# A change to a kernel

A Trainium2 kernel in Tile for eight cores. Each change is traced through the code before it is run; then its result is given, and at the end why.

## The inputs

From the reference program:

~~~python
kernel_name = 'mk_perceiver_d1_seqx_r4_670a15'
~~~

The reference program's inputs, by name, type and shape, before any split over the cores:

~~~text
x: bfloat16 [4, 256, 256]
ctx_1024: bfloat16 [4, 4096, 256]
L0_xattn_w1_w: bfloat16 [256, 256]
L0_xattn_w1_b: bfloat16 [256]
L0_xattn_w2_w: bfloat16 [256, 512]
L0_xattn_w2_b: bfloat16 [256]
L0_attn_q_w: bfloat16 [256, 256]
L0_attn_q_b: bfloat16 [256]
L0_attn_k_w: bfloat16 [256, 256]
L0_attn_k_b: bfloat16 [256]
L0_attn_v_w: bfloat16 [256, 256]
L0_attn_v_b: bfloat16 [256]
L0_attn_o_w: bfloat16 [256, 256]
L0_attn_o_b: bfloat16 [256]
L0_ffn_gate_w: bfloat16 [8, 256]
L0_ffn_wg: bfloat16 [8, 1024, 256]
L0_ffn_wu: bfloat16 [8, 1024, 256]
L0_ffn_wd: bfloat16 [8, 256, 1024]
~~~

## The kernel

This version passes the check below. Parts that the changes do not touch are left out, as marked.

~~~python
import ml_dtypes
import numpy as np
from concourse import bass, mybir
from concourse.replica_groups import get_hbm_peer
BF = mybir.dt.bfloat16
F32 = mybir.dt.float32
I32 = mybir.dt.int32
ACTF = mybir.ActivationFunctionType
OP = mybir.AluOpType
AX = mybir.AxisListType
GROUPS = [list(range(8))]
NEG = -1.0e30
CAP = 64
# ... lines 14 to 16 left out
        "x": (pair, None, None),
        "ctx_1024": (pair, "hbm", None),
    }
def kernel(tc, ins, outs):
    nc = tc.nc
    PE = nc.tensor
    V = nc.vector
    A = nc.scalar
    G = nc.gpsimd
    ident_np = np.eye(128, dtype=np.float32)
    tri_np = np.triu(np.ones((128, 128), np.float32), 1)
    iota_np = np.tile(np.arange(1, 129, dtype=np.float32)[None, :], (128, 1))
    parity = (np.arange(128) // 16) % 2
    par_np = np.stack([1 - parity, parity], axis=1).astype(np.float32)
    const_np = np.concatenate([ident_np, tri_np, iota_np, par_np], axis=1).astype(ml_dtypes.bfloat16)
    q = np.arange(128) % 64
    blk = np.arange(128) // 64
    k = np.arange(128)
    ok = (k[None, :] >= q[:, None]) & (k[None, :] <= q[:, None] + 64)
    first = ok & ((blk[:, None] == 1) | (k[None, :] >= 64))
    mask_np = np.where(np.stack([first, ok]), 0.0, NEG).astype(ml_dtypes.bfloat16)
    const_d = nc.inline_tensor(const_np, name="const_tab")
    mask_d = nc.inline_tensor(mask_np, name="mask_tab")
    with (
        tc.tile_pool(name="sb", bufs=1) as sb,
        tc.tile_pool(name="wk", bufs=2) as wk,
        tc.tile_pool(name="pT", bufs=1, space=bass.MemoryType.PSUM) as pT,
    ):
        def T(shape, dt, name):
            return sb.tile(shape, dt, name=name)
        ring = {"lo": 0, "hi": 2}
        def bank(i, name):
            return pT.tile([128, 512], F32, name=name, tag=f"b{i}")
        def ps2(name="s"):
            ring["lo"] = (ring["lo"] + 1) % 4
            return bank((ring["lo"] + 3) % 4, name)
        def ps(name="m"):
            ring["hi"] = (ring["hi"] + 1) % 4
            return bank(4 + (ring["hi"] + 3) % 4, name)
        def pt(name="t"):
            return ps(name)[:].bitcast(BF)
        wgT = T([128, 2, 1024], BF, "wgT")
        wuT = T([128, 2, 1024], BF, "wuT")
        wdT = T([128, 8, 256], BF, "wdT")
        cst = T([128, 386], BF, "cst")
        x_bf = T([128, 2, 256], BF, "x_bf")
        ctx = T([128, 16, 256], BF, "ctx")
        w1T = T([128, 2, 256], BF, "w1T")
        ctxT = T([128, 2, 2048], BF, "ctxT")
        w2T = T([128, 4, 256], BF, "w2T")
        wT = {nm: T([128, 2, 256], BF, "wT_" + nm) for nm in ("q", "k", "v", "o")}
        mask = T([128, 128], BF, "mask")
        wgn = T([128, 8, 256], BF, "wgn")
        wun = T([128, 8, 256], BF, "wun")
        wdn = T([128, 2, 1024], BF, "wdn")
        wsrc = {nm: ins[f"L0_ffn_{nm}"] for nm in ("wg", "wu", "wd")}
        xin = ins["x"][0]
        csrc = ins["ctx_1024"][0]
        cnat = csrc.rearrange("(n p) d -> p n d", p=128)
        def expert_view(nm, e):
            return wsrc[nm][bass.ds(e, 1), :, :].rearrange("a (n p) d -> p (a n) d", p=128)
        with tc.manual_schedule(engines={mybir.EngineType.SP, mybir.EngineType.Activation}):
            nc.sync.dma_start_transpose(out=w1T[:], in_=ins["L0_xattn_w1_w"][:, :])
            apid = A.partition_id()
            ahalf = apid % 2
            A.dma_start(out=x_bf[:, 1, :], in_=xin[bass.ds(128 - ahalf * 128, 128), :])
            A.dma_start(out=x_bf[:, 0, :], in_=xin[bass.ds(ahalf * 128, 128), :])
            pid = nc.sync.partition_id()
            half = pid % 2
            for i in range(2):
                nc.sync.dma_start_transpose(out=ctxT[:, :, 1024 * i : 1024 * i + 1024], in_=csrc[1024 * i : 1024 * i + 1024, :])
            for i in range(2):
                nc.sync.dma_start(out=ctx[:, 8 * i : 8 * i + 8, :], in_=cnat[:, 8 * i : 8 * i + 8, :])
            nc.sync.dma_start_transpose(out=w2T[:], in_=ins["L0_xattn_w2_w"][:, :])
            for nm in ("q", "k", "v", "o"):
                nc.sync.dma_start_transpose(out=wT[nm][:], in_=ins[f"L0_attn_{nm}_w"][:, :])
            nc.sync.dma_start(out=mask[:], in_=mask_d[bass.ds(half, 1), :, :].rearrange("a p k -> (a p) k"))
            for nm, dst in (("wg", wgn), ("wu", wun), ("wd", wdn)):
                nc.sync.dma_start(out=dst[:], in_=expert_view(nm, pid))
            A.preload_act_table_set("natural_log_exp_and_others")
# ... lines 97 to 111 stand in the diff
        ones = T([128, 128], BF, "ones")
        V.memset(ones[:], 1.0)
        one = ones[0:1, :]
        zero = T([128, 512], BF, "zero")
        V.memset(zero[:], 0.0)
        epsb = T([128, 1], F32, "epsb")
# ... lines 118 to 125 stand in the diff
            st = wk.tile([128, 6], F32, name="st" + nm)
            mv = wk.tile([128, 2], F32, name="mv" + nm)
            rs = wk.tile([128, 1], F32, name="rs" + nm)
            V.bn_stats(out=st[:], in_=src)
            V.bn_aggr(out=mv[:], in_=st[:])
            A.activation(rs[:], mv[:, 1:2], ACTF.Ln, bias=epsb[:, 0:1])
            A.activation(rs[:], rs[:], ACTF.Exp, scale=-0.5)
            return mv, rs
        def layernorm(src, dst, nm):
            mv, rs = rstd(src, nm)
            V.tensor_scalar(dst, src, mv[:, 0:1], rs[:, 0:1], OP.subtract, OP.mult)
        h1 = T([128, 2, 256], BF, "h1")
        b1c = T([128, 2], F32, "b1c")
        h1T = T([128, 2, 256], BF, "h1T")
        bfT = T([128, 2, 256], BF, "bfT")
        negm = T([128, 2, 2], F32, "negm")
        ssum = T([128, 2, 2, 2], F32, "ssum")
        negM = T([128, 2], F32, "negM")
        av = T([128, 2, 2], F32, "av")
        cv = T([128, 2, 2], F32, "cv")
        stot = T([128, 2], F32, "stot")
        rtot = T([128, 2], F32, "rtot")
        lse = T([128, 2], F32, "lse")
        zA = T([128, 130], F32, "zA")
        zB = T([128, 128], F32, "zB")
        rA = T([128, 130], F32, "rA")
        rB = T([128, 128], F32, "rB")
        zs = {1: zA[:].bitcast(BF)[:, 0:256], 0: zB[:].bitcast(BF)}
        zr = {0: rA[:].bitcast(BF)[:, 0:256], 1: rB[:].bitcast(BF)}
        units = [(1, 0), (1, 1), (0, 0), (0, 1)]
        cps, sps, pr, ptp, prT, ozp, oTt, z0 = {}, {}, {}, {}, {}, {}, {}, {}
        def s_mm(u, c):
            t, kh = units[u]
            sps[u, c] = bank(2 * (u % 2) + c, "s")
            for dc in range(2):
                k0 = 1024 * kh + 512 * c
                PE.matmul(sps[u, c][:], lhsT=bfT[:, dc, t * 128 : t * 128 + 128], rhs=ctxT[:, dc, k0 : k0 + 512], start=dc == 0, stop=dc == 1)
        cm = {}
        def s_max(u, c):
            t, kh = units[u]
            cm[u, c] = wk.tile([128, 1], F32, name=f"cm{c}")
            V.tensor_reduce(cm[u, c][:], sps[u, c][:], AX.X, OP.max, negate=True)
            if c == 1:
                V.tensor_tensor(negm[:, t, kh : kh + 1], cm[u, 0][:], cm[u, 1][:], OP.min)
        def s_exp(u, c):
            t, kh = units[u]
            pr[u, c] = wk.tile([128, 4, 128], BF, name=f"pr{c}")
            A.activation(
                pr[u, c][:].rearrange("p a b -> p (a b)"), sps[u, c][:], ACTF.Exp,
                bias=negm[:, t, kh : kh + 1], accum_out=ssum[:, t, kh, c : c + 1],
            )
        def stats_max(t):
            V.tensor_tensor(negM[:, t : t + 1], negm[:, t, 0:1], negm[:, t, 1:2], OP.min)
            A.activation(av[:, t, :], negm[:, t, :], ACTF.Exp, bias=negM[:, t : t + 1], scale=-1.0)
        def stats_sum(t):
            V.tensor_mul(ssum[:, t], av[:, t, :].unsqueeze(2).to_broadcast([128, 2, 2]), ssum[:, t])
            V.tensor_reduce(stot[:, t : t + 1], ssum[:, t].rearrange("p a b -> p (a b)"), AX.X, OP.add)
        def stats_end(t):
            A.activation(lse[:, 1 - t : 2 - t], stot[:, t : t + 1], ACTF.Ln)
            V.reciprocal(rtot[:, t : t + 1], stot[:, t : t + 1])
            V.tensor_scalar_mul(cv[:, t, :], av[:, t, :], rtot[:, t : t + 1])
            V.tensor_sub(zA[:, 129 - t : 130 - t], lse[:, 1 - t : 2 - t], negM[:, t : t + 1])
        def pt_mm(u, c):
            ptp[u, c] = bank(4 + c, "pp")[:].bitcast(BF)
            for j in range(4):
                tr(ptp[u, c][:, j * 128 : j * 128 + 128], pr[u, c][:, j, :])
        def pt_cp(u, c, op):
            prT[u, c] = wk.tile([128, 4, 128], BF, name=f"prT{c}")
            op(prT[u, c][:].rearrange("p a b -> p (a b)"), ptp[u, c][:, 0:512])
        def o_mm(u):
            t, kh = units[u]
            ozp[u] = bank(6 + u % 2, "oz")
            for dc in range(2):
# ... lines 199 to 206 stand in the diff
        def z_out(u):
            t, kh = units[u]
            if kh == 0:
                z0[t] = wk.tile([128, 256], F32, name="z0")
                A.mul(z0[t][:], ozp[u][:, 256:512], cv[:, t, 0:1])
            else:
                V.scalar_tensor_tensor(zs[t], ozp[u][:, 256:512], cv[:, t, 1:2], z0[t][:], OP.mult, OP.add)
        def send(dst, src, stream):
            with tc.collective(replica_groups=GROUPS, shared_outs=[dst[:]], sems=1, stream=stream) as cc:
                (recv,) = cc.sems
                for arm in tc.SwitchCoreId(engines=[mybir.EngineType.Pool], n=128):
                    peer = get_hbm_peer(arm.pa)
                    cc.remote_dma(
                        dst[:], src[:], remote_sem=recv, pid=peer.peer_pid,
                        routing_id=peer.peer_routing_id, dma_engine_mask=peer.peer_dma_mask,
                    )
# ... lines 223 to 230 stand in the diff
        wp = T([128, 2], F32, "wp")
        wo = T([128, 2], F32, "wo")
# ... lines 233 to 256 stand in the diff
        wgt = T([128, 8], F32, "wgt")
        wov = T([128, 8], F32, "wov")
        cntf = T([1, 1], F32, "cntf")
# ... lines 260 to 289 stand in the diff
        def make_base(t):
            basep[t] = bank(4 + t, "bs")
            PE.matmul(basep[t][:, 0:256], lhsT=one, rhs=b2r[:], start=True, stop=False)
            PE.matmul(basep[t][:, 0:256], lhsT=ident, rhs=x_bf[:, t, :], start=False, stop=False)
            for dc in range(2):
                PE.matmul(basep[t][:, 0:256], lhsT=h1T[:, dc, t * 128 : t * 128 + 128], rhs=w2T[:, dc, :], start=False, stop=False)
        DV, AC = V.tensor_copy, A.copy
# ... lines 297 to 303 stand in the diff
            hp, bp = {}, {}
            def bf_tr(t):
                hp[t] = bank(7 - t, "hp")[:].bitcast(BF)
                for dc in range(2):
                    tr(hp[t][:, dc * 128 : dc * 128 + 128], h1[:, t, dc * 128 : dc * 128 + 128])
            def bf_cp(t):
                DV(h1T[:, :, t * 128 : t * 128 + 128], hp[t][:, 0:256].rearrange("p (a b) -> p a b", a=2))
            def bf_mm(t):
                bp[t] = bank(5 - t, "bp")
                for kc in range(2):
                    for dc in range(2):
                        PE.matmul(bp[t][:, kc * 128 : kc * 128 + 128], lhsT=w1T[:, dc, kc * 128 : kc * 128 + 128], rhs=h1T[:, dc, t * 128 : t * 128 + 128], start=dc == 0, stop=dc == 1)
# ... lines 316 to 324 stand in the diff
            bf_tr(0)
            bf_out(1)
            bf_cp(0)
            s_mm(0, 0)
# ... lines 329 to 334 stand in the diff
            s_mm(1, 1)
            s_exp(0, 0)
            s_exp(0, 1)
            s_max(1, 0)
            s_max(1, 1)
            s_mm(2, 0)
            pt_mm(0, 0)
            s_mm(2, 1)
            pt_mm(0, 1)
            pt_cp(0, 0, DV)
            s_max(2, 0)
            s_exp(1, 0)
# ... lines 347 to 412 stand in the diff
            V.tensor_scalar_mul(dg[:, 0, :], ident, wp[:, 0:1])
            V.tensor_scalar_mul(dg[:, 1, :], ident, wo[:, 1:2])
            V.tensor_scalar_mul(dg[:, 2, :], ident, wp[:, 1:2])
            z_mm(3)
            PE.matmul(basep[0][:, 0:256], lhsT=dg[:, 0, :], rhs=zr[0], start=False, stop=True)
            PE.matmul(basep[1][:, 0:256], lhsT=dg[:, 1, :], rhs=zs[1], start=False, stop=False)
# ... lines 419 to 455 stand in the diff
                        for sq in range(2):
                            PE.matmul(
                                sb_[j][sq * 64 : sq * 64 + 64, (2 * c + e) * 128 : (2 * c + e) * 128 + 128],
                                lhsT=QT[32 * j : 32 * j + 32, c, e, sq * 64 : sq * 64 + 64],
# ... lines 460 to 559 stand in the diff
            V.tensor_reduce(den[:], wgt[:], AX.X, OP.add)
            V.reciprocal(den[:], den[:])
# ... lines 562 to 588 stand in the diff
                if ic == 3:
                    wtp = pt()
                    for c in range(4):
                        tr(wtp[:, c * 128 : c * 128 + 128], W0[:, c].rearrange("p e s -> p (e s)"))
                    A.copy(W0T[:].rearrange("p a b -> p (a b)"), wtp[:, 0:512])
        ys = T([128, 4, 256], BF, "ys")
        for c in range(4):
            p = ps()
            for ic in range(8):
                PE.matmul(p[:, 0:256], lhsT=hid[:, ic, 128 * c : 128 * c + 128], rhs=wdT[:, ic, :], start=ic == 0, stop=ic == 7)
            (V.tensor_copy if c % 2 == 0 else A.copy)(ys[:, c, :], p[:, 0:256])
        for k in range(2):
            part = ye[:, 2 * k : 2 * k + 2, :]
            with tc.collective(replica_groups=GROUPS, shared_outs=[part], sems=1, stream=f"ret{k}") as cc:
                (recv,) = cc.sems
                inc = cc.remote_dma_broadcast_einops(part, ys[:, 2 * k : 2 * k + 2, :], remote_sem=recv, rearrange="R (S p) c f -> S (R p) c f")
                cc.wait_inc(recv, inc, acquire=[part])
        cnt = nc.values_load(cnti[0:1, 0:1], engines=[eng.PE, eng.Activation, eng.DVE, eng.SP, eng.Pool], min_val=0, max_val=128)
        with tc.If(cnt > CAP):
            h3T2 = T([128, 2, 128], BF, "h3T2")
            acc = T([128, 256], F32, "acc")
            V.tensor_copy(acc[:], x2[:])
            p = pt()
            for dc in range(2):
                tr(p[:, dc * 128 : dc * 128 + 128], h3[:, dc * 128 : dc * 128 + 128])
            V.tensor_copy(h3T2[:].rearrange("p a b -> p (a b)"), p[:, 0:256])
            with tc.For_i(0, 8, 1) as e:
                raw = {}
                for nm, shape in (("wg", [128, 8, 256]), ("wu", [128, 8, 256]), ("wd", [128, 2, 1024])):
                    raw[nm] = wk.tile(shape, BF, name="raw_" + nm)
                    nc.sync.dma_start(out=raw[nm][:], in_=expert_view(nm, e))
                gt = wk.tile([128, 2, 1024], BF, name="ov_g")
                ut = wk.tile([128, 2, 1024], BF, name="ov_u")
                dt_ = wk.tile([128, 8, 256], BF, name="ov_d")
                for k in range(6):
                    expert_part(k, (raw["wg"], raw["wu"], raw["wd"]), (gt, ut, dt_), (V.tensor_copy, A.copy))
                hd_ = wk.tile([128, 8, 128], BF, name="ov_h")
                for ic in range(8):
                    pg, pu = ps("g"), ps("u")
                    for w, dst in ((gt, pg), (ut, pu)):
                        for hc in range(2):
                            PE.matmul(dst[:, 0:128], lhsT=w[:, hc, ic * 128 : ic * 128 + 128], rhs=h3T2[:, hc, :], start=hc == 0, stop=hc == 1)
                    sg = wk.tile([128, 128], BF, name="ov_s")
                    A.activation(sg[:], pg[:, 0:128], ACTF.Silu)
                    V.tensor_mul(hd_[:, ic, :], sg[:], pu[:, 0:128])
                p = ps()
                for ic in range(8):
                    PE.matmul(p[:, 0:256], lhsT=hd_[:, ic, :], rhs=dt_[:, ic, :], start=ic == 0, stop=ic == 7)
                V.scalar_tensor_tensor(acc[:], p[:, 0:256], wov[:, bass.ds(e, 1)], acc[:], OP.mult, OP.add)
            V.tensor_copy(x2[:], acc[:])
        p = ps()
        for c in range(4):
            PE.matmul(p[:, 0:256], lhsT=W0T[:, c, :], rhs=ye[:, c, :], start=c == 0, stop=c == 3)
# ... lines 642 to 651 stand in the diff
~~~

## The check

Each version is built for the chip and then run in the instruction-level simulator with its race detector on. The run must end, and the outputs must be finite and agree with the reference within bounds. A version can fail by a data race, a semaphore race, a deadlock, NaN or inf, wrong values, a read of memory that it has not written, or a refusal by the build. The simulator fills memory that was never written with NaN and refuses most reads of bytes that still belong to an earlier tile. Tile gives a tile its slot at its first write; tiles of one tag take their slots in the order in which the code first writes them, while other ready work may be reordered; a deadlock over slots is found when the kernel is built.

## Change 1, to the kernel above

~~~diff
--- before.py
+++ after.py
@@ -97,15 +97,17 @@
         G.dma_start(out=cst[:], in_=const_d[:, :])
         b1r = T([2, 128], BF, "b1r")
         G.dma_start(out=b1r[:], in_=ins["L0_xattn_w1_b"].rearrange("(n p) -> n p", p=128))
-        brow = T([6, 128], BF, "brow")
+        brow = T([8, 128], BF, "brow")
         b2r = T([1, 256], BF, "b2r")
         obr = T([1, 256], BF, "obr")
         gaten = T([8, 256], BF, "gaten")
+        wno = T([128, 2, 256], BF, "wno")
+        G.dma_start(out=gaten[:], in_=ins["L0_ffn_gate_w"][:, :])
+        for r, nm in ((0, "v"), (2, "q"), (4, "k"), (6, "o")):
+            G.dma_start(out=brow[r : r + 2, :], in_=ins[f"L0_attn_{nm}_b"].rearrange("(n p) -> n p", p=128))
         G.dma_start(out=b2r[:], in_=ins["L0_xattn_w2_b"].rearrange("(a n) -> a n", a=1))
-        for r, nm in ((0, "v"), (2, "q"), (4, "k")):
-            G.dma_start(out=brow[r : r + 2, :], in_=ins[f"L0_attn_{nm}_b"].rearrange("(n p) -> n p", p=128))
         G.dma_start(out=obr[:], in_=ins["L0_attn_o_b"].rearrange("(a n) -> a n", a=1))
-        G.dma_start(out=gaten[:], in_=ins["L0_ffn_gate_w"][:, :])
+        G.dma_start(out=wno[:], in_=ins["L0_attn_o_w"].rearrange("(n p) d -> p n d", p=128))
         ident = cst[:, 0:128]
         tri = cst[:, 128:256]
         iota = cst[:, 256:384]
@@ -118,8 +120,8 @@
         V.memset(epsb[:], 1e-5)
         def tr(dst, src):
             PE.transpose(dst, src, ident[0 : src.shape[0], 0 : src.shape[0]])
-        def warm(n, pool=ps2):
-            p = pool("warm")
+        def warm(n, b):
+            p = bank(b, "warm")
             for _ in range(n):
                 PE.matmul(p[:, 0:512], lhsT=zero[:, 0:128], rhs=zero[:], start=True, stop=True)
         def rstd(src, nm):
@@ -199,8 +201,8 @@
                 for j in range(8):
                     PE.matmul(ozp[u][:, dc * 128 : dc * 128 + 128], lhsT=ctx[:, 8 * kh + j, dc * 128 : dc * 128 + 128], rhs=prT[u, j // 4][:, j % 4, :], start=j == 0, stop=j == 7)
             oTt[u] = wk.tile([128, 2, 128], BF, name="oT")
-        def o_cp(u):
-            A.copy(oTt[u][:].rearrange("p a b -> p (a b)"), ozp[u][:, 0:256])
+        def o_cp(u, op):
+            op(oTt[u][:].rearrange("p a b -> p (a b)"), ozp[u][:, 0:256])
         def z_mm(u):
             for dc in range(2):
                 PE.matmul(ozp[u][:, 256:512], lhsT=oTt[u][:, dc, :], rhs=w2T[:, 2 + dc, :], start=dc == 0, stop=dc == 1)
@@ -223,8 +225,8 @@
                 cc.wait_inc(recv, 16, acquire=[dst[:]])
         gT = T([128, 2, 8], BF, "gT")
         pm = T([128, 2], F32, "pm")
-        bcol = T([128, 6], F32, "bcol")
-        bvb = T([128, 2], BF, "bvb")
+        bcol = T([128, 8], F32, "bcol")
+        bvb = T([128, 8], BF, "bvb")
         bqm = T([128, 2], F32, "bqm")
         obr2 = T([1, 256], BF, "obr2")
         cb = T([128, 2], F32, "cb")
@@ -233,24 +235,27 @@
         dg = T([128, 3, 128], BF, "dg")
         x1 = T([128, 2, 256], BF, "x1")
         h2 = T([128, 2, 256], BF, "h2")
-        h2T = T([128, 2, 192], BF, "h2T")
+        h2o = T([128, 2, 128], BF, "h2o")
+        h2p = T([128, 2, 64], BF, "h2p")
         QT = T([128, 2, 2, 128], BF, "QT")
         KT = T([128, 2, 192], BF, "KT")
         Va = T([128, 2, 16, 32], BF, "Va")
         G.memset(Va[:], 1.0)
         nm4 = [T([128, 4], BF, f"nm4_{j}") for j in range(4)]
-        Pw = T([128, 4, 4, 128], BF, "Pw")
-        PwT = T([128, 16, 128], BF, "PwT")
+        Pw = [T([128, 4, 128], BF, f"Pw{j}") for j in range(4)]
+        PwT = [T([128, 4, 128], BF, f"PwT{j}") for j in range(4)]
         rec = T([128, 16, 1], F32, "rec")
         att = T([128, 16, 16], BF, "att")
         attT = T([128, 2, 128], BF, "attT")
         x2 = T([128, 256], BF, "x2")
-        x2T = T([128, 2, 128], BF, "x2T")
+        x1T = T([128, 2, 128], BF, "x1T")
+        wog = T([128, 2, 2, 8], BF, "wog")
+        rowg = T([1, 2, 8], BF, "rowg")
         h3 = T([128, 256], BF, "h3")
         top = T([128, 8], F32, "top")
         sel = T([128, 8], BF, "sel")
         pos = T([128, 8], F32, "pos")
-        S0 = T([128, 8, CAP], BF, "S0")
+        S0 = [T([128, 4, CAP], BF, f"S0{i}") for i in range(2)]
         nv1 = T([128, 1], F32, "nv1")
         ew = T([128, 8], F32, "ew")
         den = T([128, 1], F32, "den")
@@ -260,30 +265,26 @@
         cnti = T([1, 1], I32, "cnti")
         W0 = T([128, 4, 8, 16], BF, "W0")
         W0T = T([128, 4, 128], BF, "W0T")
-        xs = T([128, 8, 2, CAP], BF, "xs")
-        xe = T([128, 8, 2, CAP], BF, "xe")
+        xs = [T([128, 8, CAP], BF, f"xs{i}") for i in range(2)]
+        xe = [T([128, 8, CAP], BF, f"xe{i}") for i in range(2)]
         ye = T([128, 4, 256], BF, "ye")
         allr = T([128, 8, 256], BF, "allr")
         gsum = T([8, 1], F32, "gsum")
         gcen = T([8, 256], BF, "gcen")
         gscr = T([8, 256], BF, "gscr")
-        def expert_piece(k, ops=None):
-            expert_part(k, (wgn, wun, wdn), (wgT, wuT, wdT), ops or (A.copy, A.copy))
-        eps = {}
-        def expert_half(k, h):
-            if h == 0:
-                eps[k] = ps2("eh")[:].bitcast(BF)
-            expert_part(k, (wgn, wun, wdn), (wgT, wuT, wdT), (A.copy, A.copy), eps[k], (h,))
-        def expert_part(k, raw, dst, ops, p=None, halves=(0, 1)):
+        def expert_piece(k, b, ops=None):
+            p = bank(b, "ep")[:].bitcast(BF)
+            expert_part(k, (wgn, wun, wdn), (wgT, wuT, wdT), ops or (A.copy, A.copy), p)
+        def expert_part(k, raw, dst, ops, p=None):
             if p is None:
                 p = pt("ep")
             src, out, m = raw[k // 2], dst[k // 2], k % 2
-            for i in [4 * h + n for h in halves for n in range(4)]:
+            for i in range(8):
                 if k < 4:
                     tr(p[:, i * 128 : i * 128 + 128], src[:, i, m * 128 : m * 128 + 128])
                 else:
                     tr(p[:, i * 128 : i * 128 + 128], src[:, i % 2, (4 * m + i // 2) * 128 : (4 * m + i // 2) * 128 + 128])
-            for h in halves:
+            for h in range(2):
                 view = out[:, m, 512 * h : 512 * h + 512] if k < 4 else out[:, 4 * m + 2 * h : 4 * m + 2 * h + 2, :].rearrange("p a b -> p (a b)")
                 ops[h](view, p[:, 512 * h : 512 * h + 512])
         basep = {}
@@ -297,7 +298,7 @@
         eng = mybir.EngineType
         with tc.manual_schedule(engines={eng.PE, eng.Activation, eng.DVE}):
             G.tensor_scalar(pm[:], cst[:, 384:386], 0.25, None, OP.mult)
-            warm(9)
+            warm(9, 0)
             ln = {t: rstd(x_bf[:, t, :], f"a{t}") for t in (1, 0)}
             for t in (1, 0):
                 V.tensor_scalar(h1[:, t, :], x_bf[:, t, :], ln[t][0][:, 0:1], ln[t][1][:, 0:1], OP.subtract, OP.mult)
@@ -316,9 +317,11 @@
             def bf_out(t):
                 for kc in range(2):
                     V.tensor_scalar(bfT[:, kc, t * 128 : t * 128 + 128], bp[t][:, kc * 128 : kc * 128 + 128], b1c[:, kc : kc + 1], 1.0 / 16.0, OP.add, OP.mult)
+            A.activation(gscr[:], gaten[:], ACTF.Copy, scale=-1.0 / 256.0, accum_out=gsum[:])
+            A.activation(gcen[:], gaten[:], ACTF.Identity, bias=gsum[:, 0:1])
             bf_tr(1)
             tr(hp[1][:, 512:514], b1r[:])
-            warm(1)
+            warm(1, 0)
             bf_cp(1)
             DV(b1c[:], hp[1][:, 512:514])
             bf_mm(1)
@@ -329,6 +332,13 @@
             s_mm(0, 1)
             s_max(0, 0)
             bf_mm(0)
+            gcp = bank(6, "gp")[:].bitcast(BF)
+            for dc in range(2):
+                tr(gcp[:, dc * 8 : 8 + dc * 8], gcen[:, dc * 128 : dc * 128 + 128])
+            tr(gcp[:, 16:24], brow[:])
+            A.copy(gT[:].rearrange("p a b -> p (a b)"), gcp[:, 0:16])
+            A.copy(bcol[:], gcp[:, 16:24])
+            A.copy(bvb[:], gcp[:, 16:24])
             s_max(0, 1)
             bf_out(0)
             s_mm(1, 0)
@@ -347,66 +357,56 @@
             s_exp(1, 1)
             pt_cp(0, 1, DV)
             s_max(2, 1)
-            o_mm(0)
             s_mm(3, 0)
             pt_mm(1, 0)
             s_mm(3, 1)
             pt_mm(1, 1)
+            o_mm(0)
             s_exp(2, 0)
             s_exp(2, 1)
             pt_cp(1, 0, DV)
             s_max(3, 0)
+            s_max(3, 1)
             pt_cp(1, 1, DV)
-            s_max(3, 1)
-            o_cp(0)
             stats_max(1)
+            o_cp(0, AC)
             stats_sum(1)
-            for buf in (rA[0:1, 0:1], rB[0:1, 0:1], xe[0:1, 0, 0, 0:1], ye[0:1, 0, 0:1], ye[0:1, 2, 0:1], allr[0:1, 0, 0:1], allr[64:65, 0, 0:1], allr[96:97, 0, 0:1]):
+            for buf in (rA[0:1, 0:1], rB[0:1, 0:1], xe[0][0:1, 0, 0:1], xe[1][0:1, 0, 0:1], ye[0:1, 0, 0:1], ye[0:1, 2, 0:1], allr[0:1, 0, 0:1], allr[64:65, 0, 0:1], allr[96:97, 0, 0:1]):
                 G.tensor_copy(buf, negm[0:1, 0, 1:2])
-            o_mm(1)
-            z_mm(0)
             pt_mm(2, 0)
             pt_mm(2, 1)
-            stats_end(1)
-            o_cp(1)
+            o_mm(1)
+            s_exp(3, 0)
+            s_exp(3, 1)
             pt_cp(2, 0, DV)
             pt_cp(2, 1, DV)
-            s_exp(3, 0)
-            s_exp(3, 1)
-            z_out(0)
-            z_mm(1)
-            stats_max(0)
-            z_out(1)
-            btp = bank(0, "bt")[:].bitcast(BF)
-            tr(btp[:, 0:6], brow[:])
-            A.copy(bcol[:], btp[:, 0:6])
-            A.copy(bvb[:], btp[:, 0:2])
-            A.activation(gscr[:], gaten[:], ACTF.Copy, scale=-1.0 / 256.0, accum_out=gsum[:])
-            G.tensor_scalar(gcen[:], gaten[:], gsum[:, 0:1], None, OP.add)
-            o_mm(2)
-            o_cp(2)
+            stats_end(1)
+            o_cp(1, DV)
+            z_mm(0)
             pt_mm(3, 0)
             pt_mm(3, 1)
+            z_mm(1)
+            z_out(0)
+            stats_max(0)
             pt_cp(3, 0, DV)
+            z_out(1)
+            pt_cp(3, 1, DV)
+            send(rA, zA, "pairA")
+            o_mm(2)
+            o_cp(2, AC)
             stats_sum(0)
-            pt_cp(3, 1, DV)
             stats_end(0)
-            send(rA, zA, "pairA")
+            o_mm(3)
             z_mm(2)
             z_out(2)
-            o_mm(3)
             V.tensor_scalar_mul(bqm[:], pm[:], bcol[:, 3:4])
             make_base(0)
             make_base(1)
-            qwp = bank(1, "gp")[:].bitcast(BF)
-            for dc in range(2):
-                tr(qwp[:, dc * 8 : 8 + dc * 8], gcen[:, dc * 128 : dc * 128 + 128])
             for t in range(2):
                 V.tensor_sub(cb[:, t : t + 1], zA[:, 129 - t : 130 - t], rA[:, 128 + t : 129 + t])
             V.tensor_scalar_min(cb[:], cb[:], 80.0)
             A.activation(cb[:], cb[:], ACTF.Exp)
-            o_cp(3)
-            A.copy(gT[:].rearrange("p a b -> p (a b)"), qwp[:, 0:16])
+            o_cp(3, AC)
             V.tensor_scalar_add(wp[:], cb[:], 1.0)
             V.reciprocal(wp[:], wp[:])
             V.tensor_mul(wo[:], wp[:], cb[:])
@@ -419,37 +419,44 @@
             z_out(3)
             send(rB, zB, "pairB")
             V.scalar_tensor_tensor(x1[:, 0, :], zs[0], wo[:, 0:1], basep[0][:, 0:256], OP.mult, OP.add)
-            sb_ = [ps2("sw")[:] for _ in range(4)]
+            sb_ = [bank(j, "sw")[:] for j in range(4)]
             for j in range(2):
                 PE.matmul(sb_[j], lhsT=ident, rhs=mask[:].unsqueeze(1).to_broadcast([128, 4, 128]), start=True, stop=True)
             PE.matmul(basep[1][:, 0:256], lhsT=dg[:, 2, :], rhs=zr[1], start=False, stop=True)
             for j in range(2, 4):
                 PE.matmul(sb_[j], lhsT=ident, rhs=mask[:].unsqueeze(1).to_broadcast([128, 4, 128]), start=True, stop=True)
+            expert_piece(0, 6)
             ln = {0: rstd(x1[:, 0, :], "b0"), 1: rstd(basep[1][:, 0:256], "b1")}
             V.tensor_scalar(h2[:, 0, :], x1[:, 0, :], ln[0][0][:, 0:1], ln[0][1][:, 0:1], OP.subtract, OP.mult)
+            hp = bank(7, "hp")[:].bitcast(BF)
+            for dc in range(2):
+                tr(hp[:, dc * 128 : dc * 128 + 128], h2[:, 0, dc * 128 : dc * 128 + 128])
+            A.copy(h2o[:].rearrange("p a b -> p (a b)"), hp[:, 0:256])
             V.tensor_scalar(h2[:, 1, :], basep[1][:, 0:256], ln[1][0][:, 0:1], ln[1][1][:, 0:1], OP.subtract, OP.mult)
-            hp = pt()
-            for dc in range(2):
-                tr(hp[:, dc * 128 : dc * 128 + 128], h2[:, 0, dc * 128 : dc * 128 + 128])
-            V.tensor_copy(h2T[:, :, 64:192], hp[:, 0:256].rearrange("p (a b) -> p a b", a=2))
-            hp = pt()
+            hp = bank(4, "hp")[:].bitcast(BF)
             for dc in range(2):
                 tr(hp[:, dc * 128 : dc * 128 + 128], h2[:, 1, dc * 128 : dc * 128 + 128])
-            V.tensor_copy(h2T[:, :, 0:64], hp[:, 0:256].rearrange("p (a b) -> p a b", a=2)[:, :, 64:128])
-            qps = [ps("qp") for _ in range(2)]
+            V.tensor_copy(h2p[:], hp[:, 0:256].rearrange("p (a b) -> p a b", a=2)[:, :, 64:128])
+            qps = [bank(5 + c, "qp") for c in range(2)]
             for c in range(2):
                 for dc in range(2):
-                    PE.matmul(qps[c][:, 0:128], lhsT=wT["q"][:, dc, c * 128 : c * 128 + 128], rhs=h2T[:, dc, 64:192], start=dc == 0, stop=dc == 1)
-            kps = [ps("kp") for _ in range(2)]
+                    PE.matmul(qps[c][:, 0:128], lhsT=wT["q"][:, dc, c * 128 : c * 128 + 128], rhs=h2o[:, dc, :], start=dc == 0, stop=dc == 1)
+            kps = [bank(7 if c == 0 else 4, "kp") for c in range(2)]
             for c in range(2):
-                for dc in range(2):
-                    PE.matmul(kps[c][:, 0:192], lhsT=wT["k"][:, dc, c * 128 : c * 128 + 128], rhs=h2T[:, dc, :], start=dc == 0, stop=dc == 1)
+                for a, b, src in ((64, 192, h2o), (0, 64, h2p)):
+                    for dc in range(2):
+                        PE.matmul(kps[c][:, a:b], lhsT=wT["k"][:, dc, c * 128 : c * 128 + 128], rhs=src[:, dc, :], start=dc == 0, stop=dc == 1)
             for e in range(2):
                 V.tensor_scalar(QT[:, 0, e, :], qps[0][:, 0:128], bcol[:, 2:3], pm[:, e : e + 1], OP.add, OP.mult)
                 A.activation(QT[:, 1, e, :], qps[1][:, 0:128], ACTF.Identity, bias=bqm[:, e : e + 1], scale=pm[:, e : e + 1])
             V.tensor_scalar_add(KT[:, 0, :], kps[0][:, 0:192], bcol[:, 4:5])
             A.activation(KT[:, 1, :], kps[1][:, 0:192], ACTF.Identity, bias=bcol[:, 5:6])
-            expert_piece(0, (V.tensor_copy, V.tensor_copy))
+            vp = bank(5, "vp")
+            for dc in range(2):
+                PE.matmul(vp[:, 256:512], lhsT=h2o[:, dc, :], rhs=wT["v"][:, dc, :], start=dc == 0, stop=dc == 1)
+            for r0, src in ((0, h2p[:]), (64, h2o[:, :, 0:64])):
+                for dc in range(2):
+                    PE.matmul(vp[r0 : r0 + 64, 0:256], lhsT=src[:, dc, :], rhs=wT["v"][:, dc, :], start=dc == 0, stop=dc == 1)
             for j in range(4):
                 for c in range(2):
                     for e in range(2):
@@ -460,100 +467,118 @@
                                 rhs=KT[32 * j : 32 * j + 32, c, sq * 64 : sq * 64 + 128],
                                 start=False, stop=True, skip_group_check=True,
                             )
-            vp = ps("vp")
-            for sq in (1, 0):
-                for dc in range(2):
-                    PE.matmul(vp[:, sq * 256 : sq * 256 + 256], lhsT=h2T[:, dc, sq * 64 : sq * 64 + 128], rhs=wT["v"][:, dc, :], start=dc == 0, stop=dc == 1)
             for sq in range(2):
                 A.copy(Va[:, sq, :, 0:16], vp[:, sq * 256 : sq * 256 + 256].rearrange("p (h d) -> p h d", d=16))
-            wpt = {}
+            rp = bank(6, "rp")
+            for dc in range(2):
+                tr(rp[:].bitcast(BF)[:, dc * 128 : dc * 128 + 128], x1[:, 0, dc * 128 : dc * 128 + 128])
+            for dc in range(2):
+                for oc in range(2):
+                    PE.matmul(rp[:, 256 + dc * 8 : 264 + dc * 8], lhsT=wno[:, oc, dc * 128 : dc * 128 + 128], rhs=gT[:, oc, :], start=oc == 0, stop=oc == 1)
+            A.copy(x1T[:].rearrange("p a b -> p (a b)"), rp[:].bitcast(BF)[:, 0:256])
+            wogp = rp[:, 256:272].rearrange("p (a b) -> p a b", a=2)
+            A.copy(wog[:, 0], wogp)
             def w_sub(j):
                 PE.matmul(sb_[j], lhsT=ident, rhs=nm4[j][:].unsqueeze(2).to_broadcast([128, 4, 128]), start=False, stop=True, skip_group_check=True)
+            def w_max(j):
+                V.tensor_reduce(nm4[j][:], sb_[j].rearrange("p (g n) -> p g n", g=4), AX.X, OP.max, negate=True)
             def w_exp(j):
-                A.activation(Pw[:, j].rearrange("p a b -> p (a b)"), sb_[j], ACTF.Exp)
-            def w_tr(j, op):
-                p = pt("wpt")
+                A.activation(Pw[j][:].rearrange("p a b -> p (a b)"), sb_[j], ACTF.Exp)
+            def w_tr(j, b, op):
+                p = bank(b, "wpt")[:].bitcast(BF)
                 for g in range(4):
-                    tr(p[:, g * 128 : g * 128 + 128], Pw[:, j, g, :])
-                op(PwT[:, 4 * j : 4 * j + 4, :].rearrange("p a b -> p (a b)"), p[:, 0:512])
+                    tr(p[:, g * 128 : g * 128 + 128], Pw[j][:, g, :])
+                op(PwT[j][:].rearrange("p a b -> p (a b)"), p[:, 0:512])
             def w_pv(j):
                 for g in range(4):
                     hd = 8 * (g // 2) + 2 * j + g % 2
                     for sq in range(2):
-                        PE.matmul(po[sq * 64 : sq * 64 + 64, hd, 0:17], lhsT=PwT[:, 4 * j + g, sq * 64 : sq * 64 + 64], rhs=Va[:, sq, hd, 0:17], start=True, stop=True)
-            for j in range(4):
-                V.tensor_reduce(nm4[j][:], sb_[j].rearrange("p (g n) -> p g n", g=4), AX.X, OP.max, negate=True)
+                        PE.matmul(po[sq * 64 : sq * 64 + 64, hd, 0:17], lhsT=PwT[j][:, g, sq * 64 : sq * 64 + 64], rhs=Va[:, sq, hd, 0:17], start=True, stop=True)
+            w_max(0)
             w_sub(0)
+            w_exp(0)
+            w_max(1)
             w_sub(1)
-            obp = ps("obp")
+            w_exp(1)
+            obp = bank(7, "obp")
             for dc in range(2):
                 PE.matmul(obp[0:1, 0:256], lhsT=bvb[:, dc : dc + 1], rhs=wT["o"][:, dc, :], start=dc == 0, stop=dc == 1)
-            w_exp(0)
-            w_exp(1)
+            w_max(2)
+            w_tr(0, 5, V.tensor_copy)
             w_sub(2)
+            w_exp(2)
+            V.tensor_sub(wog[:, 1], wogp, wog[:, 0])
+            w_max(3)
+            w_tr(1, 6, V.tensor_copy)
             w_sub(3)
+            w_exp(3)
             V.tensor_add(obr2[:], obp[0:1, 0:256], obr[:])
-            w_tr(0, V.tensor_copy)
-            w_exp(2)
-            w_exp(3)
-            w_tr(1, V.tensor_copy)
-            expert_piece(1)
-            po = ps("pw")[:].rearrange("p (h d) -> p h d", d=32)
+            pl = bank(0, "pl")
+            for dc in range(2):
+                PE.matmul(pl[0:1, 16:24], lhsT=bvb[:, 6 + dc : 7 + dc], rhs=gT[:, dc, :], start=dc == 0, stop=False)
+            for dc in range(2):
+                for hl in range(2):
+                    PE.matmul(pl[0:1, 16:24], lhsT=bvb[:, dc : dc + 1], rhs=wog[:, hl, dc, :], start=False, stop=dc + hl == 2)
+            A.copy(rowg[:, 0], pl[0:1, 16:24])
+            V.tensor_sub(rowg[:, 1], pl[0:1, 16:24], rowg[:, 0])
+            po = bank(4, "pw")[:].rearrange("p (h d) -> p h d", d=32)
             w_pv(0)
-            w_tr(2, V.tensor_copy)
+            w_tr(2, 7, V.tensor_copy)
             w_pv(1)
-            w_tr(3, V.tensor_copy)
+            w_tr(3, 5, V.tensor_copy)
+            expert_piece(1, 1)
             w_pv(2)
             w_pv(3)
-            expert_piece(2)
-            warm(1)
+            for dc in range(2):
+                PE.matmul(pl[:, 0:8], lhsT=x1T[:, dc, :], rhs=gT[:, dc, :], start=dc == 0, stop=False)
+            for hl in range(2):
+                PE.matmul(pl[:, 0:8], lhsT=one, rhs=rowg[:, hl, :], start=False, stop=False)
+            px = bank(6, "px")
+            PE.matmul(px[:, 0:256], lhsT=ident, rhs=x1[:, 0, :], start=True, stop=False)
+            PE.matmul(px[:, 0:256], lhsT=one, rhs=obr2[:], start=False, stop=False)
+            expert_piece(2, 2)
             V.reciprocal(rec[:], po[:, :, 16:17])
             V.tensor_mul(att[:], po[:, :, 0:16], rec[:].to_broadcast([128, 16, 16]))
-            px = ps("px")
-            PE.matmul(px[:, 0:256], lhsT=ident, rhs=x1[:, 0, :], start=True, stop=False)
-            PE.matmul(px[:, 0:256], lhsT=one, rhs=obr2[:], start=False, stop=False)
-            ap_ = pt()
+            ap_ = bank(5, "ap")[:].bitcast(BF)
             for dc in range(2):
                 tr(ap_[:, dc * 128 : dc * 128 + 128], att[:].rearrange("p h d -> p (h d)")[:, dc * 128 : dc * 128 + 128])
             V.tensor_copy(attT[:].rearrange("p a b -> p (a b)"), ap_[:, 0:256])
-            expert_half(3, 0)
+            warm(1, 3)
+            for dc in range(2):
+                for hl in range(2):
+                    PE.matmul(pl[:, 0:8], lhsT=attT[:, dc, :], rhs=wog[:, hl, dc, :], start=False, stop=dc + hl == 2)
             for dc in range(2):
                 PE.matmul(px[:, 0:256], lhsT=attT[:, dc, :], rhs=wT["o"][:, dc, :], start=False, stop=dc == 1)
-            A.copy(x2[:], px[:, 0:256])
-            expert_half(3, 1)
-            ln3 = rstd(px[:, 0:256], "c")
-            xp = pt()
-            for dc in range(2):
-                tr(xp[:, dc * 128 : dc * 128 + 128], x2[:, dc * 128 : dc * 128 + 128])
-            expert_half(4, 0)
-            V.tensor_copy(x2T[:].rearrange("p a b -> p (a b)"), xp[:, 0:256])
-            pl = ps("pl")
-            warm(1)
-            for dc in range(2):
-                PE.matmul(pl[:, 0:8], lhsT=x2T[:, dc, :], rhs=gT[:, dc, :], start=dc == 0, stop=dc == 1)
-            warm(2)
-            expert_half(4, 1)
             V.max(out=top[:], in_=pl[:, 0:8])
             V.tensor_scalar(sel[:], pl[:, 0:8], top[:, 1:2], None, OP.is_ge)
-            V.tensor_scalar(h3[:], x2[:], ln3[0][:, 0:1], ln3[1][:, 0:1], OP.subtract, OP.mult)
-            pc = ps("pc")
+            A.copy(x2[:], px[:, 0:256])
+            ln3 = rstd(px[:, 0:256], "c")
+            pc = bank(4, "pc")
             PE.matmul(pc[:, 0:8], lhsT=tri, rhs=sel[:], start=True, stop=True)
-            warm(2)
+            warm(1, 3)
+            expert_piece(3, 1)
             V.scalar_tensor_tensor(pos[:], pc[:, 0:8], 1.0, sel[:], OP.add, OP.mult)
-            dp = [ps("dp") for _ in range(2)]
-            for hh in range(2):
+            dp = {(hc, hh): bank((7, 5, 2, 3)[2 * hh + hc], "dp") for hh in range(2) for hc in range(2)}
+            def slots(hh):
                 V.tensor_tensor(
-                    S0[:, 4 * hh : 4 * hh + 4, :], iota[:, 0:CAP].unsqueeze(1).to_broadcast([128, 4, CAP]),
+                    S0[hh][:], iota[:, 0:CAP].unsqueeze(1).to_broadcast([128, 4, CAP]),
                     pos[:, 4 * hh : 4 * hh + 4].unsqueeze(2).to_broadcast([128, 4, CAP]), OP.is_equal,
                 )
+            slots(0)
+            V.tensor_scalar(h3[:], x2[:], ln3[0][:, 0:1], ln3[1][:, 0:1], OP.subtract, OP.mult)
+            slots(1)
+            for hh in range(2):
                 for hc in range(2):
-                    PE.matmul(dp[hc][:, 256 * hh : 256 * hh + 256], lhsT=h3[:, hc * 128 : hc * 128 + 128], rhs=S0[:, 4 * hh : 4 * hh + 4, :].rearrange("p e s -> p (e s)"), start=True, stop=True)
-            V.tensor_copy(xs[:, :, 0, :], dp[0][:].rearrange("p (e s) -> p e s", e=8))
-            A.copy(xs[:, :, 1, :], dp[1][:].rearrange("p (e s) -> p e s", e=8))
+                    PE.matmul(dp[hc, hh][:, 0:256], lhsT=h3[:, hc * 128 : hc * 128 + 128], rhs=S0[hh][:].rearrange("p e s -> p (e s)"), start=True, stop=True)
+            for hh in range(2):
+                V.tensor_copy(xs[0][:, 4 * hh : 4 * hh + 4, :].rearrange("p e s -> p (e s)"), dp[0, hh][:, 0:256])
+                A.copy(xs[1][:, 4 * hh : 4 * hh + 4, :].rearrange("p e s -> p (e s)"), dp[1, hh][:, 0:256])
             PE.matmul(pc[0:1, 16:24], lhsT=ones[:, 0:1], rhs=sel[:], start=True, stop=True)
-            warm(1)
             V.tensor_scalar(nv1[:], top[:, 0:1], ln3[1][:, 0:1], -1.0, OP.mult, OP.mult)
             A.activation(ew[:], pl[:, 0:8], ACTF.Exp, bias=nv1[:, 0:1], scale=ln3[1][:, 0:1])
+            A.preload_act_table_set("silu_and_others")
+            expert_piece(4, 2, (V.tensor_copy, A.copy))
+            expert_piece(5, 3, (V.tensor_copy, V.tensor_copy))
             V.tensor_reduce(cntf[:], pc[0:1, 16:24], AX.X, OP.max)
             V.tensor_copy(cnti[:], cntf[:])
             V.tensor_mul(wgt[:], ew[:], sel[:])
@@ -562,27 +587,25 @@
             V.tensor_scalar_mul(wgt[:], wgt[:], den[:, 0:1])
             V.tensor_scalar(wov[:], pos[:], float(CAP), None, OP.is_gt)
             V.tensor_mul(wov[:], wov[:], wgt[:])
-            V.tensor_mul(
-                W0[:].rearrange("p c e s -> p e c s"), S0[:].rearrange("p e (c s) -> p e c s", s=16),
-                wgt[:].unsqueeze(2).unsqueeze(3).to_broadcast([128, 8, 4, 16]),
-            )
-            A.preload_act_table_set("silu_and_others")
-            expert_piece(5, (V.tensor_copy, V.tensor_copy))
-            warm(1)
-        with tc.collective(replica_groups=GROUPS, shared_outs=[xe[:]], sems=1, stream="disp") as cc:
-            (recv,) = cc.sems
-            inc = cc.remote_dma_broadcast_einops(
-                xe[:].rearrange("p r c s -> p r (c s)"), xs[:].rearrange("p e c s -> p e (c s)"),
-                remote_sem=recv, rearrange="R p S f -> S p R f",
-            )
-            cc.wait_inc(recv, inc, acquire=[xe[:]])
+            for hh in range(2):
+                V.tensor_mul(
+                    W0[:, :, 4 * hh : 4 * hh + 4, :].rearrange("p c e s -> p e c s"), S0[hh][:].rearrange("p e (c s) -> p e c s", s=16),
+                    wgt[:, 4 * hh : 4 * hh + 4].unsqueeze(2).unsqueeze(3).to_broadcast([128, 4, 4, 16]),
+                )
+            warm(1, 1)
+        for hc in range(2):
+            with tc.collective(replica_groups=GROUPS, shared_outs=[xe[hc][:]], sems=1, stream=f"disp{hc}") as cc:
+                (recv,) = cc.sems
+                inc = cc.remote_dma_broadcast_einops(xe[hc][:], xs[hc][:], remote_sem=recv, rearrange="R p S f -> S p R f")
+                cc.wait_inc(recv, inc, acquire=[xe[hc][:]])
         hid = T([128, 8, 512], BF, "hid")
         with tc.manual_schedule(engines={eng.PE, eng.Activation, eng.DVE}):
             for ic in range(8):
                 pg, pu = (ps2("g")[:], ps2("u")[:]) if ic % 2 == 0 else (ps("g")[:], ps("u")[:])
-                for w, dst in ((wgT, pg), (wuT, pu)):
-                    for hc in range(2):
-                        PE.matmul(dst, lhsT=w[:, hc, ic * 128 : ic * 128 + 128], rhs=xe[:, :, hc, :].rearrange("p r (c s) -> p c r s", s=16), start=hc == 0, stop=hc == 1)
+                order = [(hc, i) for hc in range(2) for i in range(2)] if ic == 0 else [(hc, i) for i in range(2) for hc in range(2)]
+                for hc, i in order:
+                    w, dst = ((wgT, pg), (wuT, pu))[i]
+                    PE.matmul(dst, lhsT=w[:, hc, ic * 128 : ic * 128 + 128], rhs=xe[hc][:].rearrange("p r (c s) -> p c r s", s=16), start=hc == 0, stop=hc == 1)
                 sg = wk.tile([128, 512], BF, name="sg")
                 A.activation(sg[:], pg, ACTF.Silu)
                 V.tensor_mul(hid[:, ic, :], sg[:], pu)
@@ -642,10 +665,14 @@
         fin = T([128, 256], BF, "fin")
         V.tensor_add(fin[:], p[:, 0:256], x2[:])
         osrc = outs[0][:, :, :].flatten().rearrange("(r p f) -> p r f", r=8, p=128)
+        parts = []
         for k, (a, b) in enumerate(((0, 64), (64, 96), (96, 128))):
             part = allr[a:b]
             with tc.collective(replica_groups=GROUPS, shared_outs=[part], sems=1, stream=f"gath{k}") as cc:
                 (recv,) = cc.sems
                 inc = cc.remote_dma_broadcast_einops(part, fin[a:b, :], remote_sem=recv, repeat="R p f -> S p R f")
                 cc.wait_inc(recv, inc, acquire=[part])
-            (A if k == 1 else nc.sync).dma_start(out=osrc[a:b], in_=part)
+            parts.append((a, b, part))
+        with tc.manual_schedule(engines={eng.SP}):
+            for a, b, part in parts:
+                nc.sync.dma_start(out=osrc[a:b], in_=part)
~~~

### Trace

1. Hunks in order.
 - Constants: `brow` grows to [8,128], `wno` [128,2,256] is new, GpSimd loads are reordered.
 - `warm(n, b)` takes a fixed bank tag.
 - `o_cp(u, op)` takes its engine.
 - `bcol` and `bvb` become 8 wide.
 - Tiles: `h2T` splits into `h2o`/`h2p`; `Pw`, `PwT`, `S0`, `xs`, `xe` become lists; `x1T`, `wog`, `rowg` are new.
 - `expert_piece(k, b, ops)` takes a bank.
 - Gate centring moves to ScalarE, and its transposes to bank 6.
 - Attention: the unit pipeline is reordered; `send(rA, zA, "pairA")` and `stats_end(0)` move.
 - Window attention: banks are numbered explicitly, and router logits come through `wog`.
 - Dispatch: four `dp` banks, two collectives `disp0`/`disp1`.
 - Tail: the output DMAs are gathered on SP.

2. `brow` rows: `((0, "v"), (2, "q"), (4, "k"), (6, "o"))` writes rows 0 to 7. `tr(gcp[:, 16:24], brow[:])` gives 8 columns. `bcol[:, 2:3]` and `bqm`'s `bcol[:, 3:4]` are q, 4 and 5 are k, and `bvb[:, 6 + dc : 7 + dc]` is o. All eight rows have a writer.

3. Is bank 6 free for `gcp`? `hp[1] = bank(7-1)` held b6. Its readers are `bf_cp(1)` and `DV(b1c[:], ...)`, both printed earlier. `gcp` is read by three `A.copy`, then `ozp[0]` takes b6 in `o_mm(0)`. Each transpose has an even count (8 bf16) at an even start, which meets the pair rule the Trainium skill states in PSUM — Partial Sum Buffer. `gcen` is written by the Identity activation with `bias=gsum[:, 0:1]`, after the Copy whose `accum_out` writes `gsum`. Both writers precede the reads.

4. Unit pipeline, slots: `s_mm(2, *)` uses b0/b1 after `s_exp(0, *)`, and `s_mm(3, *)` uses b2/b3 after `s_exp(1, *)`. `pt_mm(1, 0)` takes b4 after `pt_cp(0, 0, DV)`, and `pt_mm(2, 0)` after `pt_cp(1, 0, DV)`. `o_mm(2)` takes b6 after `z_out(0)`, and `o_mm(3)` takes b7 after `z_out(1)`. Every release stands above the next first write, so no slot cycle shows here.

5. Who writes `zA` before it is sent? The tile is `zA = T([128, 130], F32, "zA")`. The view `zs[1] = zA[:].bitcast(BF)[:, 0:256]` covers 256 * 2 = 512 bytes, that is fp32 columns 0 to 127. `z_out(1)` (unit (1,1)) writes that view. Statistics go in through `V.tensor_sub(zA[:, 129 - t : 130 - t], ...)`: t = 1 writes column 128, t = 0 writes column 129.

6. New order by hand: `stats_end(1)` writes column 128; `z_out(0)`, `stats_max(0)`, `pt_cp(3, 0, DV)`, then `z_out(1)` writes columns 0 to 127; `pt_cp(3, 1, DV)`; `send(rA, zA, "pairA")`; `o_mm(2)`; `o_cp(2, AC)`; `stats_sum(0)`; `stats_end(0)`. The old order had `stats_end(0)` directly above the send. The call now transfers `src[:]`, all 130 columns, while column 129 has not been written.

7. Could a dependency delay the send past `stats_end(0)`? Tile derives dependencies from the traced order. The send is traced first, so the later DVE write of column 129 becomes a write after a read and waits for the send. The opposite edge does not exist. Is there another writer of column 129? The pre-touch loop writes `rA`, `rB`, `xe`, `ye` and `allr`, not `zA`; no memset of `zA` is printed, and `zB` is a separate tile. `z_out` reaches column 127 at most. So bytes 516 to 519 of each partition's `zA` row are read unwritten on every schedule.

8. Consequence: `zA` lies in pool `sb` with one slot, in its own tag, so those bytes carry the NaN fill. They would arrive in the peer's `rA` column 129. `V.tensor_sub(cb[:, t : t + 1], zA[:, 129 - t : 130 - t], rA[:, 128 + t : 129 + t])` with t = 1 reads that column, and `wp`, `wo`, `dg[:, 2, :]` and `x1` follow from it. The value is needed: it is the peer's statistic for its t = 0 rows, so the column is not padding.

9. Remaining, window attention: `rp` on b6 keeps bf16 bytes 0 to 511 apart from fp32 columns 256 to 271 (bytes 1024 to 1087). `V.tensor_sub(wog[:, 1], wogp, wog[:, 0])` is its last reader and stands above `w_tr(1, 6, ...)`. It has one PSUM input, which is legal. `vp` writes partitions 0 to 63 and 64 to 127 at columns 0 to 255, and those four `start=dc == 0` groups run in sequence.

10. `pl` on b0 comes after `w_exp(0)`. The group at `pl[0:1, 16:24]` ends with `stop=dc + hl == 2` before `pl[:, 0:8]` starts. Clearing bits leaves data, so `rowg`'s reads stay valid. The long group then ends at the second `wog` pass, with no other start in b0 between.

11. Dispatch: `dp` banks are 7, 5, 2, 3. Their former tiles `w_tr(2, 7)`, `ap_`, `expert_piece(2, 2)` and `warm(1, 3)` have all been consumed above. `expert_piece(4, 2)` and `expert_piece(5, 3)` follow the copies into `xs`. `xe[hc]` keeps [128,8,64], and `p r (c s) -> p c r s` gives 4*8*16 = 512 columns, one bank. The two `disp` streams mirror the `ret{k}` form with their own `sems`.

12. Tail: each `part` is acquired by `wait_inc` before SP's DMA reads it; the three ranges 0:64, 64:96 and 96:128 are disjoint.

13. Weighing: the slot and bank moves trace cleanly. The early send is certain on every schedule and precedes all the later new code. It should be met as a transfer that reads `zA[:, 129:130]` before any write; NaN in the result would be its consequence, so the unwritten read ranks first and NaN second.

Verdict before the run: it reads memory that it has not written, or goes out of bounds (chance of passing: 4 in 100).

### Result

The version read memory that it had not written, or went out of bounds.

~~~text
concourse.bass_interp.WorkerFailure: Worker process crashed during simulation: 5 (exit code 1), 7 (exit code 1)
Worker 5 raised RuntimeError: Attempt to read data for sbuf tensor zA_178 (id: 44) accessed memory that's partially uninitialized
(The other workers' errors are in this exception's `raised`, and on stderr.)
~~~

## Trying a fix

Step 7 found this: worker 5's `zA_178` is the tile `zA`, whose column 129 is still unwritten at `send(rA, zA, "pairA")`. The send has to follow `stats_end(0)`. The `zB` send already follows `z_out(3)`, so it needs nothing.

~~~diff
--- before.py
+++ after.py
@@ -392,9 +392,9 @@
             z_out(1)
             pt_cp(3, 1, DV)
-            send(rA, zA, "pairA")
             o_mm(2)
             o_cp(2, AC)
             stats_sum(0)
             stats_end(0)
+            send(rA, zA, "pairA")
             o_mm(3)
             z_mm(2)
~~~

With the send traced after `stats_end(0)`, its read of `zA` depends on columns 0 to 127, 128 and 129. Both readers of `rA` still stand below it, and no tile or bank use moves, so no slot cycle arises. The remaining risk is a second fault in code that the crash kept from running, such as the router sums through `wog` or the numbered banks; the trace of those holds, so a pass is likely. Chance of passing: 88 in 100.

The patched version passed the check.

The patched version passed in the simulator, not on a chip, which confirms that `stats_end(0)` belongs above the send. It cures the fault. It gives up the send's start ahead of unit 2's `o_mm(2)` and `o_cp(2, AC)`. No other printed place needs the same mend. The forecast's "the trace of those holds" is too broad for the banks: nothing reads the tile of `warm(1, 3)`.

## Why change 1 failed

A transfer reads its whole source, so every byte of it needs a writer that is traced above the send. Tile takes dependencies from the traced order, so a later write can only wait for the send. This comes from the code's order and the stated check. Before the change, `stats_end(0)` directly above the send protected it.

On a chip the result would be wrong: stale bytes would set column 1 of the peer's `wp` and `wo`.

The trace in hindsight. The verdict before the run was right. Steps 5 to 7 decided it, and step 8 shows why the column matters. Step 9 is false in "those four `start=dc == 0` groups": the loop gives four matmuls in two groups, one per `r0`. Step 11 is false in saying the former tiles "have all been consumed": nothing reads the tile of `warm(1, 3)`; only the other three have readers. Step 8 is false in saying that `x1` follows from `rA` column 129: the only printed write of `x1` is `x1[:, 0, :]`, which uses column 0 of `wp` and `wo`, while column 1 goes through `dg` into `basep[1]` and `h2[:, 1, :]`. None of these touches the cause. The patched version passed with the slot and bank moves and the split dispatch in place, though no run tested any of them alone.

To carry over. When a send moves earlier in a pipeline, or a write of its source moves later, list every column range of the source tile and its writer, small statistics columns included, and confirm each writer stands above the send.
